# A change to a kernel

A Trainium2 kernel in raw Bass. Each change is traced through the code before it is run; then its result is given, and at the end why.

## The inputs

From the reference program:

~~~python
kernel_name = 'mk_dlrm_tower_d1_rec_r8_9b7a50'
~~~

The reference program's inputs, by name, type and shape:

~~~text
r_bottom_mlp_out: float32 [2048, 128]
ids: int32 [2048, 27]
tbl_0: float32 [1250, 128]
tbl_1: float32 [1250, 128]
tbl_2: float32 [125000, 128]
tbl_3: float32 [1250, 128]
tbl_4: float32 [1000, 128]
tbl_5: float32 [1250, 128]
tbl_6: float32 [12500, 128]
tbl_7: float32 [1000, 128]
tbl_8: float32 [1250, 128]
tbl_9: float32 [1000, 128]
tbl_10: float32 [1250, 128]
tbl_11: float32 [1000, 128]
tbl_12: float32 [1000, 128]
tbl_13: float32 [1250, 128]
tbl_14: float32 [1250, 128]
tbl_15: float32 [1000, 128]
tbl_16: float32 [1250, 128]
tbl_17: float32 [12500, 128]
tbl_18: float32 [12500, 128]
tbl_19: float32 [12500, 128]
tbl_20: float32 [1000, 128]
tbl_21: float32 [1250, 128]
tbl_22: float32 [12500, 128]
tbl_23: float32 [1250, 128]
tbl_24: float32 [1000, 128]
tbl_25: float32 [12500, 128]
tbl_26: float32 [12500, 128]
W_top1: float32 [607, 512]
b_top1: float32 [512]
W_top2: float32 [512, 256]
b_top2: float32 [256]
W_top3: float32 [256, 1]
~~~

## The kernel

This version passes the check below. Parts that the changes do not touch are left out, as marked.

~~~python
from contextlib import ExitStack
import concourse.bass as bass
from concourse import mybir
F32 = mybir.dt.float32
F32R = mybir.dt.float32r
I32 = mybir.dt.int32
U32 = mybir.dt.uint32
ALU = mybir.AluOpType
ACT = mybir.ActivationFunctionType
P = 128
QUADS = 4
QS = P // QUADS
HALF = 2 * P
BANK = 512
BANKS = 5
SELECTED = 10
SPAN = 8
RING = 5
TILE_SLOTS = 2
ID_SLOTS = 10
STAGE_OF = [0, 1, 2, 3, 0, 1, 2, 3, 0, 1]
def table_chunks(rows):
    chunks = -(-rows // P)
# ... lines 24 to 26 left out
def dlrm_tower(nc, bottom, ids, sel_ids, gather_tables, select_tables, w_top1, b_top1, w_top2, b_top2, w_top3, out):
    B, D = bottom.shape
    NGA, NSEL = len(gather_tables), len(select_tables)
    NF = NGA + NSEL
    HALVES = B // HALF
    TILES = 2 * HALVES
    PAIRS = NF * (NF - 1) // 2
    H1, H2 = w_top1.shape[1], w_top2.shape[1]
    M1, M2 = H1 // P, H2 // P
    QN = HALF // QUADS
    assert D == P and w_top1.shape[0] == D + PAIRS + D and NF < QS and M1 == 4 and M2 == 2
    NG = NF - 1
    PAIR_ROWS = [min(P, PAIRS - a) for a in range(0, PAIRS, P)]
    CH = len(PAIR_ROWS)
    X_ORDER = [CH] + list(reversed(range(CH)))
    ONES = PAIR_ROWS[-1]
    X_ROWS = PAIR_ROWS[:-1] + [ONES + 1, D]
    PACKS = []
    for f in range(1, NF):
        k, g = f * (f - 1) // 2, 0
        while g < f:
            n = min(f - g, P - k % P)
            PACKS.append((f, g, n, k // P, k % P))
# ... lines 50 to 59 stand in the diff
    shapes = sorted({t.shape[0] for t in select_tables})
    FOURS = []
    for rows in shapes:
        of_shape = [i for i in range(NSEL) if select_tables[i].shape[0] == rows]
# ... lines 64 to 66 left out
    CHUNKS = [table_chunks(t.shape[0])[1] for t in select_tables]
    CHUNK_AT = [sum(CHUNKS[:i]) for i in range(NSEL)]
    TWOS = [(four[a:a + 2], k, chunks) for four, k, chunks in FOURS for a in range(0, len(four), 2)]
    TWOS = TWOS[:1] + TWOS[-1:] + TWOS[1:-2] + [([i], k, chunks) for four, k, chunks in TWOS[-2:-1] for i in four]
# ... lines 71 to 76 left out
    SETS = [TWOS] + [FOURS] * (HALVES - 1)
    ONEHOTS = [[(j, c) for j, (_, _, chunks) in enumerate(sets) for c in range(chunks)] for sets in SETS]
    OH_AT = [sum(len(one) for one in ONEHOTS[:h]) for h in range(HALVES + 1)]
    ROW_IDS = sorted({c for _, _, c in FOURS})
    ROW_AT = {c: sum(x for x in ROW_IDS if x < c) for c in ROW_IDS}
    GRAMS = P // QUADS // SPAN
    TWO = QUADS // 2
    SIDE = P // 2
    ROWS = SIDE + TWO * NF
    COLS = TWO * NG
    def rows_behind(h, j):
        if h:
            return {len(FOURS) - 2: range(NGR - 1), len(FOURS) - 1: range(NGR - 1, NGR)}.get(j, range(0))
# ... lines 90 to 101 stand in the diff
        claim(*key)
        signal(*key)
    def take_select(h, j):
        for b in range(-(-len(SETS[h][j][0]) // 2)):
            claim("select", h, j, b)
    def take_rows(t, groups=range(NGR)):
# ... lines 108 to 124 stand in the diff
            take_rows(t, [g])
    take_gram(0)
    take_gram(1)
    take_select(1, 0)
    take_rows(2)
    take_select(1, 1)
    take_select(1, 2)
# ... lines 132 to 154 stand in the diff
    out_v = out.rearrange("(m s t b) one -> t m s (b one)", s=QUADS, t=2, b=QS)
    grams = nc.dram_tensor("grams", [TILES, QUADS, NF, NG, QS], F32, kind="Internal").ap()
    with ExitStack() as ctx:
        def sb(name, shape, dt=F32):
            return ctx.enter_context(nc.sbuf_tensor(name, shape, dt))
        def sem(name):
            return ctx.enter_context(nc.semaphore(name))
        ident = sb("ident", [P, P])
# ... lines 163 to 165 left out
        onehot = sb("onehot", [P, RING, 4 * HALF], F32R)
        tab_hi = sb("tab_hi", [P, sum(CHUNKS), D], F32R)
        tab_lo = sb("tab_lo", [P, sum(CHUNKS), D], F32R)
        emb = sb("emb", [P, TILE_SLOTS, NGA, D])
        embT = sb("embT", [P, 2, P, NF])
        inter = sb("inter", [P, COLS, QS])
        misc = sb("misc", [P, (CH + 1) * HALF])
        with nc.sbuf_tensor("raw_hi", [P, M1 + 2, HALF], F32) as raw_hi, nc.sbuf_tensor("raw_lo", [P, M1 + 2, HALF], F32) as raw_lo:
# ... lines 174 to 200 stand in the diff
        row_idf = ctx.enter_context(nc.psum_tensor("row_idf", [P, sum(ROW_IDS)], F32))
        gram = ctx.enter_context(nc.psum_tensor("gram", [P, 2, SPAN, SIDE], F32))
        hi_banks = gram[:, :, :, :].rearrange("p n q c -> p n (q c)")
        ids_loaded = [sem("ids_loaded_first"), sem("ids_loaded_second"), sem("ids_loaded_rest")]
        ids_bc_first = [sem(f"ids_bc_first_{j}") for j in range(len(TWOS))]
        ids_bc_loaded = [sem(f"ids_bc_loaded_{j}") for j in range(len(FOURS))]
        row_id_ready = sem("row_id_ready")
# ... lines 208 to 213 left out
        piece_hi = sem("piece_hi")
        w1_loaded = [sem(f"w1_loaded_{c}") for c in range(CH + 1)]
        w2_loaded = sem("w2_loaded")
        w1_bot_summed = sem("w1_bot_summed")
        w1_hi_ready = sem("w1_hi_ready")
        w1_split = sem("w1_split")
        ones_ready = sem("ones_ready")
# ... lines 221 to 226 stand in the diff
        onehot_used = sem("onehot_used")
        filled = sem("filled")
        freed = [sem(f"freed_{b}") for b in range(BANKS)]
        grammed = sem("grammed")
# ... lines 231 to 236 stand in the diff
        bot_loaded = sem("bot_loaded")
        bottom_hi_ready = sem("bottom_hi_ready")
        y_stored = sem("y_stored")
        block = ctx.enter_context(nc.Block())
        def bank(*key):
            return work[:, use[key][0], :]
        def is_filled(eng, *key):
            eng.wait_ge(filled, fill[key])
        def is_freed(eng, *key):
            eng.wait_ge(freed[use[key][0]], use[key][1] + 1)
        def freeing(*key):
            return freed[use[key][0]]
        def by_tile(*key):
            return bank(*key)[:, 0:HALF].rearrange("d (s t b) -> d t s b", s=QUADS, t=2)
        def load_packs_of_tile(eng, t, packs, loaded):
            at = t % 2 * QUADS
            for f, g, n, c, k in packs:
                eng.dma_start(packed[k:k + n, c, at * QS:(at + QUADS) * QS].rearrange("k (s n) -> k s n", s=QUADS),
                              grams[t, :, f, g:g + n, :].rearrange("s k n -> k s n")).then_inc(loaded[c], 16)
        def store_quads(eng, t, quads):
            for q in quads:
                row, col = q // TWO * SIDE + q % TWO * NF, q % TWO * NG
# ... lines 259 to 265 left out
        def _(sp):
# ... lines 267 to 275 left out
            for n, i in enumerate(TABLE_ORDER):
# ... lines 277 to 284 left out
                k, chunks = table_chunks(select_tables[i].shape[0])
# ... lines 286 to 300 left out
            for j, (four, _, _) in enumerate(FOURS):
                sp.wait_ge(onehot_ready, max(n for n, (two, _) in enumerate(ONEHOTS[0]) if SETS[0][two][0][0] in four) + 1)
                load_ids(1, j)
                if j == 0:
                    load_w1(X_ORDER[CH])
                    sp.dma_start(raw_w2[:, 1, :, :], w_top2.rearrange("(c p) n -> p c n", p=P)).then_inc(w2_loaded, 16)
            sp.wait_ge(table_hi, NSEL)
            sp.wait_ge(table_lo, len(PIECES))
            sp.dma_start(bot[:, :, :], bottom_v[0]).then_inc(bot_loaded, 16)
            for h in range(HALVES):
                if 0 < h < HALVES - 1:
# ... lines 312 to 332 stand in the diff
                    sp.wait_ge(ones_ready, 1)
                if h + 1 < HALVES:
                    load_packs(sp, h, PACKS, packs_loaded)
                else:
                    load_packs_of_tile(sp, 2 * h + 1, SP_PACKS, packs_loaded)
            is_freed(sp, "y", 0)
            sp.dma_start(out_v[0], y_rows[0:HALVES, :].rearrange("m (s b) -> m s b", s=QUADS)).then_inc(y_stored, 16)
            sp.wait_ge(y_stored, 32)
        @block.gpsimd
        def _(pool):
# ... lines 343 to 348 left out
            for t in range(TILES):
# ... lines 350 to 353 left out
                for g, features in enumerate(GROUPS):
                    if t >= TILE_SLOTS:
                        is_filled(pool, "rows", t - TILE_SLOTS, g)
                    for f in features:
                        pool.indirect_dma_start(
                            out=emb[:, t % TILE_SLOTS, f, :], out_offset=None, in_=gather_tables[f],
                            in_offset=bass.IndirectOffsetOnAxis(ap=ids_all[:, t % ID_SLOTS, f:f + 1].bitcast(U32), axis=0),
# ... lines 361 to 367 stand in the diff
        def _(pe):
            def take_bank(*key):
                b, n = use[key]
                if n:
                    pe.wait_ge(freed[b], n)
                return work[:, b, :]
            def select(h, j):
                four, k, chunks = SETS[h][j]
                banks = [take_bank("select", h, j, b) for b in range(-(-len(four) // 2))]
                for c in range(chunks):
                    at = OH_AT[h] + ONEHOTS[h].index((j, c))
                    pe.wait_ge(onehot_ready, at + 1)
                    for i, f in enumerate(four):
                        if h == 0 and c == 0:
                            pe.wait_ge(table_hi, TABLE_ORDER.index(f) + 1)
                        if h == 0 and c % PIECE == 0:
                            pe.wait_ge(table_lo, PIECE_AT[TABLE_ORDER.index(f), c] + 1)
                        out = banks[i // 2][:, i % 2 * HALF:(i % 2 + 1) * HALF]
                        for part in (tab_hi, tab_lo):
                            mm = nc.tensor.matmul(out, part[0:k, CHUNK_AT[f] + c, :], onehot[0:k, at % RING, i * HALF:(i + 1) * HALF],
                                                  start=(c == 0 and i % 2 == 0 and part is tab_hi),
                                                  stop=(c == chunks - 1 and part is tab_lo), skip_group_check=True)
                    mm.then_inc(onehot_used, 1)
            def rows(t, groups):
                for g in groups:
                    features = GROUPS[g]
                    pe.wait_ge(gathered[t % TILE_SLOTS][g], (t // TILE_SLOTS + 1) * 16 * len(features))
                    out = take_bank("rows", t, g)
                    for j, f in enumerate(features):
                        last = nc.tensor.transpose(out[:, j * P:(j + 1) * P], emb[:, t % TILE_SLOTS, f, :], ident[:, :])
                    last.then_inc(filled, 1)
            def products(t, us):
                for b, n in enumerate(upto["gram", t]):
                    pe.wait_ge(freed[b], n)
                for u in us:
                    n = t * GRAMS + u
                    if n >= 2:
                        pe.wait_ge(extracted, n - 1)
                    for q in range(SPAN):
                        a = (u * SPAN + q) * QUADS
                        for side in range(2):
                            two = tile_embT(t)[:, a + side * TWO:a + (side + 1) * TWO, :]
                            last = nc.tensor.matmul(gram[side * SIDE:side * SIDE + TWO * NF, n % 2, q, 0:COLS], two.rearrange("d s f -> d (s f)"),
                                                    two[:, :, 0:NG], start=True, stop=True)
                    last.then_inc(grammed, 1)
            def bottom_rows(h):
                pe.wait_ge(bot_loaded, (h + 1) * 16)
                out = take_bank("bottom", h)
# ... lines 416 to 460 stand in the diff
                select(0, j)
                for t, g in FIRST_ROWS[j]:
                    rows(t, [g])
            products(0, range(GRAMS))
            select(1, 0)
            products(1, range(GRAMS))
            rows(2, range(NGR))
            select(1, 1)
            select(1, 2)
            products(2, range(GRAMS))
# ... lines 471 to 497 stand in the diff
            is_filled(eng, "rows", t, g)
            copy(tile_embT(t)[:, :, f:f + k],
                 bank("rows", t, g)[:, 0:k * P].rearrange("d (f n) -> d n f", n=P)).then_inc(freeing("rows", t, g), 1)
        @block.vector
        def _(dve):
            dve.memset(ident[:, :], 0.0).then_inc(ident_zeroed, 1)
# ... lines 504 to 506 left out
            def split_piece(p):
                n, a, count = PIECES[p]
                i = TABLE_ORDER[n]
                rows = slice(CHUNK_AT[i] + a, CHUNK_AT[i] + a + count)
# ... lines 511 to 513 left out
            def one_hot(h, n):
                j, c = ONEHOTS[h][n]
                four, k, chunks = SETS[h][j]
                at = OH_AT[h] + n
# ... lines 518 to 527 left out
            def sum_w1_bottom():
                dve.wait_ge(w1_loaded[CH], 32)
                nc.vector.tensor_tensor(raw_w1[:, 1, CH, :], raw_w1[:, 1, CH, :], raw_w1[:, 0, CH, :], ALU.add).then_inc(w1_bot_summed, 1)
            def split_w1(c):
                k = X_ROWS[c]
                dve.wait_ge(w1_hi_ready, X_ORDER.index(c) + 1)
                nc.vector.tensor_tensor(w1_lo[0:k, c, :], raw_w1[0:k, 1, c, :], w1_hi[0:k, c, :].bitcast(F32), ALU.subtract).then_inc(w1_split, 1)
            def split_w2():
# ... lines 536 to 571 stand in the diff
                    for i in SETS[0][j][0]:
                        split_piece(PIECE_AT[TABLE_ORDER.index(i), c // PIECE * PIECE])
            for n in range(len(ONEHOTS[1])):
                if n == RING:
                    sum_w1_bottom()
                if n == 8 + RING:
# ... lines 578 to 580 left out
                    dve.wait_ge(table_hi, NSEL)
                    dve.memset(packed[ONES // QS * QS:ONES + 1, CH - 1, :], 1.0).then_inc(ones_ready, 1)
                one_hot(1, n)
            split_bottom(0)
# ... lines 585 to 605 stand in the diff
                n, a, count = PIECES[p]
                act.wait_ge(table_staged[STAGE_OF[n]], 32 * STAGE_OF[:n + 1].count(STAGE_OF[n]))
                if p >= 2:
                    act.wait_ge(table_lo, p - 1)
                nc.scalar.copy(hi_banks[0:K, p % 2, 0:count * D].bitcast(F32R), stage[STAGE_OF[n]][0:K, a * D:(a + count) * D]).then_inc(piece_hi, 1)
            def round_table(n):
                i = TABLE_ORDER[n]
                rows = slice(CHUNK_AT[i], CHUNK_AT[i] + CHUNKS[i])
                nc.scalar.copy(tab_hi[0:K, rows, :].rearrange("p c d -> p (c d)"), stage[STAGE_OF[n]][0:K, 0:CHUNKS[i] * D]).then_inc(table_hi, 1)
            def round_first(j):
                for p in PIECES_OF[j][:2]:
                    round_piece(p)
                round_table(PIECES[PIECES_OF[j][0]][0])
            def round_others(j):
                if len(TWOS[j][0]) > 1:
# ... lines 621 to 630 stand in the diff
                    act.wait_ge(w1_bot_summed, 1)
                else:
                    act.wait_ge(w1_loaded[c], 32 if c == CH - 1 else 16)
                nc.scalar.copy(w1_hi[0:k, c, :], raw_w1[0:k, 1, c, :]).then_inc(w1_hi_ready, 1)
            def round_w2():
                act.wait_ge(w2_loaded, 16)
                nc.scalar.copy(w2_hi[:, :, :].rearrange("p c n -> p (c n)"), raw_w2[:, 1, :, :].rearrange("p c n -> p (c n)")).then_inc(w2_hi_ready, 1)
            def select_out(h, j):
                four, k, chunks = SETS[h][j]
                act.wait_ge(onehot_used, OH_AT[h] + max(x for x, one in enumerate(ONEHOTS[h]) if one[0] == j) + 1)
                for b in range(-(-len(four) // 2)):
                    two = four[2 * b:2 * b + 2]
                    f, n = NGA + two[0], len(two)
                    chosen = bank("select", h, j, b)[:, 0:n * HALF].rearrange("d (f i p) -> d i p f", f=n, p=P)
                    if h == 1:
                        nc.scalar.copy(tile_embT(2)[:, :, f:f + n], chosen[:, 0, :, :])
                        nc.scalar.copy(tile_embT(3)[:, :, f:f + n], chosen[:, 1, :, :]).then_inc(freeing("select", h, j, b), 1)
                    else:
                        nc.scalar.copy(embT[:, :, :, f:f + n], chosen).then_inc(freeing("select", h, j, b), 1)
            def extract(t, u):
                n = t * GRAMS + u
                act.wait_ge(grammed, n + 1)
                if t:
                    act.wait_ge(stored, 16 * QUADS * t)
                nc.scalar.copy(inter[0:ROWS, :, u * SPAN:(u + 1) * SPAN],
# ... lines 656 to 662 stand in the diff
                    k = X_ROWS[c]
                    act.wait_ge(packs_loaded[c], 16 * PACKS_OF[c] * (h + 1))
# ... lines 665 to 687 stand in the diff
            def rows_all(t):
                for g in range(NGR):
                    rows_out(act, nc.scalar.copy, t, g)
            def extract_all(t):
                for u in range(GRAMS):
                    extract(t, u)
            round_first(0)
            round_others(0)
            round_first(1)
            for j in range(len(TWOS)):
                if j + 1 < len(TWOS):
                    round_others(j + 1)
# ... lines 700 to 707 stand in the diff
            for c in X_ORDER:
                round_w1(c)
            round_w2()
# ... lines 711 to 714 left out
            select_out(1, 2)
            extract_all(2)
            round_bottom(0)
# ... lines 718 to 751 stand in the diff
            act.dma_start(out_v[1], y_rows[HALVES:, :].rearrange("m (s b) -> m s b", s=QUADS)).then_inc(y_stored, 16)
NF = 27
D = 128
def kernel(**inputs):
# ... lines 756 to 761 left out
    def take(name, a):
        a = _np.ascontiguousarray(a)
        arrays[f"in_{name}"] = a
        return nc.dram_tensor(f"in_{name}", a.shape, _mybir.dt.from_np(a.dtype), kind="ExternalInput").ap()
# ... lines 766 to 771 left out
    at = [D + a * (a - 1) // 2 + b for a, b in pairs]
# ... lines 773 to 785 left out
~~~

## The check

Each version is built for the chip and then run in the instruction-level simulator with its race detector on. The run must end, and the outputs must be finite and agree with the reference within bounds. A version can fail by a data race, a semaphore race, a deadlock, NaN or inf, wrong values, a read of memory that it has not written, or a refusal by the build. The simulator fills memory that was never written with NaN and refuses most reads of bytes that still belong to an earlier tile.

## Change 1, to the kernel above

~~~diff
--- before.py
+++ after.py
@@ -50,10 +50,11 @@
             k, g = k + n, g + n
     PACKS.sort(key=lambda pack: -pack[3])
     PACKS_OF = [len([pack for pack in PACKS if pack[3] == c]) for c in range(CH)]
-    POOL_PACKS = PACKS[5::6]
+    POOL_PACKS = PACKS[2::5]
     SP_PACKS, ACT_PACKS = [[pack for pack in PACKS if pack not in POOL_PACKS][n::2] for n in range(2)]
-    EARLY_PACKS = [PACKS[n::2] for n in range(2)]
-    POOL_PACKS_OF, EARLY_POOL_OF = [[len([pack for pack in packs if pack[3] == c]) for c in range(CH)] for packs in (POOL_PACKS, EARLY_PACKS[1])]
+    EARLY_POOL, EARLY_ACT = PACKS[1::4], PACKS[3::8]
+    EARLY_SP = [pack for pack in PACKS if pack not in EARLY_POOL + EARLY_ACT]
+    POOL_PACKS_OF, EARLY_POOL_OF = [[len([pack for pack in packs if pack[3] == c]) for c in range(CH)] for packs in (POOL_PACKS, EARLY_POOL)]
     assert CH == 3
     NGR = -(-NGA // 4)
     GROUPS = [list(range(g * NGA // NGR, (g + 1) * NGA // NGR)) for g in range(NGR)]
@@ -90,12 +91,16 @@
         return range(0)
     FIRST_ROWS = [[], [(0, 0)], [(0, 1), (0, 2)], [(0, 3), (0, 4)], [(1, 0), (1, 1)], [(1, 2), (1, 3), (1, 4)]]
     assert len(TWOS) == len(FIRST_ROWS) and NGR == 5 and len(FOURS) == 3 and HALVES > 3
+    TAIL = TILES - 3
+    LAST_ROWS = [range(0, 2), range(2, NGR - 1), range(NGR - 1, NGR)]
     SET_START = [four[0] for four, _, _ in TWOS]
-    use, fill, used, upto = {}, {}, [0] * BANKS, {}
+    use, fill, used, upto, embedded = {}, {}, [0] * BANKS, {}, [0] * BANKS
     def claim(*key):
         n = use["next"] = use.get("next", -1) + 1
         use[key] = (n % BANKS, used[n % BANKS])
         used[n % BANKS] += 1
+        if key[0] in ("select", "rows"):
+            embedded[n % BANKS] = used[n % BANKS]
     def signal(*key):
         fill[key] = len(fill) + 1
     def take(*key):
@@ -108,17 +113,7 @@
         for g in groups:
             take("rows", t, g)
     def take_gram(t):
-        upto["gram", t] = list(used)
-    def take_mlp(h, *layers):
-        for layer in layers:
-            for m in range({"mlp1": 2, "mlp2": M2, "mlp3": 1}[layer]):
-                take(layer, h, m)
-    def claim_mlp1(h):
-        for m in range(2):
-            claim("mlp1", h, m)
-    def signal_mlp1(h):
-        for m in range(2):
-            signal("mlp1", h, m)
+        upto["gram", t] = list(embedded)
     for j in range(len(TWOS)):
         take_select(0, j)
         for t, g in FIRST_ROWS[j]:
@@ -132,23 +127,48 @@
     take_gram(2)
     take("bottom", 0)
     take_rows(3)
+    take("mlp1", 0)
+    take("mlp1", 1)
+    take("turn", 0)
     take_gram(3)
-    take_mlp(0, "mlp1")
-    take("bottom", 1)
+    take("mlp2", 0)
     for h in range(2, HALVES):
-        for j in range(len(SETS[h])):
-            take_select(h, j)
-            take_rows(2 * h, rows_behind(h, j))
-        take("bottom", h)
+        b, a, last = 2 * h - 3, 2 * h - 2, h + 1 == HALVES
+        take_select(h, 0)
+        take_select(h, 1)
+        take_rows(2 * h, rows_behind(h, 1))
+        take("turn", b)
+        take_select(h, 2)
+        take_rows(2 * h, rows_behind(h, 2))
+        take("mlp2", b)
+        take("bottom", h - 1)
         take_gram(2 * h)
-        take_mlp(h - 2, "mlp2", "mlp3")
-        take_rows(2 * h + 1)
-        take_gram(2 * h + 1)
-        take_mlp(h - 1, "mlp1")
-    claim_mlp1(HALVES - 1)
-    take_mlp(HALVES - 2, "mlp2", "mlp3")
-    signal_mlp1(HALVES - 1)
-    take_mlp(HALVES - 1, "mlp2", "mlp3")
+        if last:
+            take("mlp1", a)
+            take("bottom", h)
+            take_rows(2 * h + 1, LAST_ROWS[0])
+            take("turn", a)
+            take_rows(2 * h + 1, LAST_ROWS[1])
+            take("mlp2", a)
+            take_rows(2 * h + 1, LAST_ROWS[2])
+            take_gram(2 * h + 1)
+        else:
+            take_rows(2 * h + 1)
+            take("mlp1", a)
+            take("mlp1", a + 1)
+            take("turn", a)
+            take_gram(2 * h + 1)
+            take("mlp2", a)
+    take("mlp1", TILES - 3)
+    take("turn", TILES - 3)
+    take("mlp1", TILES - 2)
+    take("mlp2", TILES - 3)
+    claim("mlp1", TILES - 1)
+    take("turn", TILES - 2)
+    take("mlp2", TILES - 2)
+    signal("mlp1", TILES - 1)
+    take("turn", TILES - 1)
+    take("mlp2", TILES - 1)
     take("y", 0)
     ids_v = ids.rearrange("(n p) f -> p n f", p=P)
     bottom_v = bottom.rearrange("(m b p) d -> m p b d", b=HALF // P, p=P)
@@ -174,27 +194,38 @@
             pass
         with nc.sbuf_tensor("embT_third", [P, P, NF], F32) as embT_third:
             pass
-        with (nc.sbuf_tensor("raw_x", [P, 2, M1 + 2, HALF], F32), nc.sbuf_tensor("raw_h2", [P, M2, HALF], F32), nc.sbuf_tensor("raw_w1", [P, 2, CH + 1, H1], F32) as raw_w1,
+        with (nc.sbuf_tensor("raw_x", [P, 2, M1 + 2, HALF], F32), nc.sbuf_tensor("raw_bc", [P, 2, H2], F32), nc.sbuf_tensor("raw_w1", [P, 2, CH + 1, H1], F32) as raw_w1,
               nc.sbuf_tensor("raw_w2", [P, 2, M1, H2], F32) as raw_w2):
             pass
         x_hi = sb("x_hi", [P, M1 + 2, HALF], F32R)
         x_lo = sb("x_lo", [P, M1 + 2, HALF], F32R)
-        h2 = sb("h2", [P, M2, HALF])
+        b2_bc = sb("b2_bc", [P, H2])
+        w3_bc = sb("w3_bc", [P, H2])
         w1_hi = sb("w1_hi", [P, CH + 1, H1], F32R)
         w1_lo = sb("w1_lo", [P, CH + 1, H1], F32R)
         w2_hi = sb("w2_hi", [P, M1, H2], F32R)
         w2_lo = sb("w2_lo", [P, M1, H2], F32R)
-        small = sb("small", [P, 2 * M2])
-        w3, b2 = small[:, 0:M2], small[:, M2:2 * M2]
-        assert P * NF <= 2 * (M1 + 2) * HALF + M2 * HALF
+        assert P * NF <= 2 * (M1 + 2) * HALF + 2 * H2
         y = row_id[:, 0:TILES].bitcast(F32)
         y_rows = misc[0:TILES, CH * HALF:CH * HALF + P]
         packed = misc[:, 0:CH * HALF].rearrange("p (c n) -> p c n", c=CH)
         bot = misc[:, CH * HALF:(CH + 1) * HALF].rearrange("p (b d) -> p b d", d=D)
-        PAIRS_AT, ODD_AT, H1_AT = 2, M1 + 1, [3, 4, 1, 2]
+        BOTTOM_AT, PAIRS_AT, H1_AT = 0, 1, M1
         stage = [misc, inter[:, :, :].rearrange("p c n -> p (c n)")] + [raw[:, 1:, :].rearrange("p c n -> p (c n)") for raw in (raw_hi, raw_lo)]
         assert max(CHUNKS) * D <= min(COLS * QS, (M1 + 1) * HALF) and D * (HALF // P) == HALF and CH == 3 and len(TABLE_ORDER) == len(STAGE_OF)
         assert all(CHUNKS[i] * D <= (CH + 1) * HALF for n, i in enumerate(TABLE_ORDER) if STAGE_OF[n] == 0)
+        def h1_raw(t):
+            return emb[:, 0, (t - TAIL) * M1:(t - TAIL + 1) * M1, :].rearrange("p c d -> p (c d)") if t >= TAIL else raw_hi[:, H1_AT:, :].rearrange("p c n -> p (c n)")
+        def h1_hi(t):
+            return onehot[:, t - TAIL, 0:H1] if t >= TAIL else x_hi[:, H1_AT:, :].rearrange("p c n -> p (c n)")
+        def h1_lo(t):
+            return onehot[:, t - TAIL, H1:2 * H1] if t >= TAIL else x_lo[:, H1_AT:, :].rearrange("p c n -> p (c n)")
+        def scaled(t):
+            return emb[:, 0, 3 * M1 + (t - TAIL - 1) * M2:3 * M1 + (t - TAIL) * M2, :].rearrange("p c d -> p (c d)") if t > TAIL else raw_lo[:, H1_AT, :]
+        def bottom_hi(h):
+            return onehot[:, RING - 1, 0:HALF] if h + 1 == HALVES else x_hi[:, BOTTOM_AT, :]
+        def bottom_lo(h):
+            return onehot[:, RING - 1, HALF:2 * HALF] if h + 1 == HALVES else x_lo[:, BOTTOM_AT, :]
         def tile_embT(t):
             return embT_third if t == 2 else embT[:, 0 if t == 3 else t % 2, :, :]
         work = ctx.enter_context(nc.psum_tensor("work", [P, BANKS, BANK], F32))
@@ -221,6 +252,7 @@
         w2_hi_ready = sem("w2_hi_ready")
         w2_split = sem("w2_split")
         h1_hi_ready = sem("h1_hi_ready")
+        y_ready = sem("y_ready")
         weights_loaded = sem("weights_loaded")
         gathered = [[sem(f"gathered_{t}_{g}") for g in range(NGR)] for t in range(TILE_SLOTS)]
         onehot_ready = sem("onehot_ready")
@@ -231,6 +263,8 @@
         extracted = sem("extracted")
         stored = sem("stored")
         packs_loaded = [sem(f"packs_loaded_{c}") for c in range(CH)]
+        packs_early_pool = [sem(f"packs_early_pool_{c}") for c in range(CH)]
+        packs_early = [sem(f"packs_early_{c}") for c in range(CH)]
         packs_pool = [sem(f"packs_pool_{c}") for c in range(CH)]
         packed_hi_ready = sem("packed_hi_ready")
         packed_split = sem("packed_split")
@@ -312,21 +346,20 @@
                     sp.wait_ge(onehot_ready, OH_AT[h + 1])
                     for j in range(len(FOURS)):
                         load_ids(h + 1, j)
+                if h:
+                    is_filled(sp, "bottom", h - 1)
+                    sp.dma_start(bot[:, :, :], bottom_v[h]).then_inc(bot_loaded, 16)
                 store(2 * h)
                 if 2 * h + 2 == TILES - ID_SLOTS:
                     is_filled(sp, "rows", 2 * h + 1, NGR - 1)
                     sp.dma_start(ids_all[:, 0:2 * h + 2, :], ids_v[:, ID_SLOTS:, :]).then_inc(ids_loaded[2], 16)
-                if 0 < h < HALVES - 1:
-                    n = h if h > 1 else 0
-                    is_filled(sp, "bottom", n)
-                    sp.dma_start(bot[:, :, :], bottom_v[n + 1]).then_inc(bot_loaded, 16)
+                if h == 1:
+                    for row, wide in ((b_top2, b2_bc), (w_top3.rearrange("n one -> (n one)"), w3_bc)):
+                        sp.dma_start(wide[:, :], row.rearrange("(o n) -> o n", o=1).to_broadcast([P, H2])).then_inc(weights_loaded, 16)
                 if h + 1 == HALVES:
                     sp.wait_ge(packed_split, CH * h)
-                    load_packs_of_tile(sp, 2 * h, EARLY_PACKS[0], packs_loaded)
+                    load_packs_of_tile(sp, 2 * h, EARLY_SP, packs_early)
                 store(2 * h + 1)
-                if h == 1:
-                    is_filled(sp, "bottom", 1)
-                    sp.dma_start(bot[:, :, :], bottom_v[2]).then_inc(bot_loaded, 16)
                 if 0 < h < HALVES - 1:
                     sp.wait_ge(packed_split, CH * h)
                 elif h == 0:
@@ -361,7 +394,7 @@
                         ).then_inc(gathered[t % TILE_SLOTS][g], 16)
             pool.wait_ge(packed_split, CH * (HALVES - 1))
             pool.wait_ge(stored, 16 * QUADS * (TILES - 1))
-            load_packs_of_tile(pool, TILES - 2, EARLY_PACKS[1], packs_pool)
+            load_packs_of_tile(pool, TILES - 2, EARLY_POOL, packs_early_pool)
             pool.wait_ge(stored, 16 * QUADS * TILES)
             load_packs_of_tile(pool, TILES - 1, POOL_PACKS, packs_pool)
         @block.tensor
@@ -416,45 +449,40 @@
                 for b in range(HALF // P):
                     last = nc.tensor.transpose(out[:, b * P:(b + 1) * P], bot[:, b, :], ident[:, :])
                 last.then_inc(filled, 1)
-            def mlp1(h, chunks=X_ORDER):
-                if h == 0:
+            def mlp1(t, chunks=X_ORDER):
+                h, side = t // 2, slice(t % 2 * P, (t % 2 + 1) * P)
+                if t == 0:
                     pe.wait_ge(w1_split, CH + 1)
-                blocks = [(take_bank if X_ORDER[0] in chunks else bank)("mlp1", h, m // 2)[:, m % 2 * HALF:(m % 2 + 1) * HALF] for m in range(M1)]
+                out = (take_bank if X_ORDER[0] in chunks else bank)("mlp1", t)
                 for c in chunks:
-                    n = X_ORDER.index(c)
-                    k, at = X_ROWS[c], h % 2 * ODD_AT if c == CH else PAIRS_AT + c
+                    n, k = X_ORDER.index(c), X_ROWS[c]
                     if c == CH:
                         is_freed(pe, "bottom", h)
+                        hi, lo = bottom_hi(h)[:, side], bottom_lo(h)[:, side]
                     else:
-                        pe.wait_ge(packed_split, h * CH + n)
-                    for m, out in enumerate(blocks):
-                        cols = slice(m * P, (m + 1) * P)
-                        nc.tensor.matmul(out, w1_hi[0:k, c, cols], x_hi[0:k, at, :], start=(n == 0 and m % 2 == 0), stop=False, skip_group_check=True)
-                        nc.tensor.matmul(out, w1_hi[0:k, c, cols], x_lo[0:k, at, :], start=False, stop=False, skip_group_check=True)
-                        last = nc.tensor.matmul(out, w1_lo[0:k, c, cols], x_hi[0:k, at, :], start=False, stop=(n == CH), skip_group_check=True)
-                        if n == CH and m % 2:
-                            last.then_inc(filled, 1)
-            def mlp2(h):
-                if h == 0:
-                    pe.wait_ge(weights_loaded, 16 * 2)
+                        pe.wait_ge(packed_split, h * CH + n if h + 1 < HALVES else (h + t % 2) * CH + n)
+                        hi, lo = x_hi[0:k, PAIRS_AT + c, side], x_lo[0:k, PAIRS_AT + c, side]
+                    nc.tensor.matmul(out, hi, w1_hi[0:k, c, :], start=(n == 0), stop=False, skip_group_check=True)
+                    nc.tensor.matmul(out, hi, w1_lo[0:k, c, :], start=False, stop=False, skip_group_check=True)
+                    last = nc.tensor.matmul(out, lo, w1_hi[0:k, c, :], start=False, stop=(n == CH), skip_group_check=True)
+                if X_ORDER[-1] in chunks:
+                    last.then_inc(filled, 1)
+            def turn(t):
+                is_freed(pe, "mlp1", t)
+                out = take_bank("turn", t)
+                for c in range(M1):
+                    last = nc.tensor.transpose(out[:, c * P:(c + 1) * P], h1_raw(t)[:, c * P:(c + 1) * P], ident[:, :])
+                last.then_inc(filled, 1)
+            def mlp2(t):
+                if t == 0:
                     pe.wait_ge(w2_split, 1)
-                for m in range(M2):
-                    out = take_bank("mlp2", h, m)[:, 0:HALF]
-                    for c in range(M1):
-                        if m == 0:
-                            is_freed(pe, "mlp1", h, c // 2)
-                        cols, at = slice(m * P, (m + 1) * P), H1_AT[c]
-                        nc.tensor.matmul(out, w2_hi[:, c, cols], x_hi[:, at, :], start=(c == 0), stop=False)
-                        nc.tensor.matmul(out, w2_hi[:, c, cols], x_lo[:, at, :], start=False, stop=False)
-                        last = nc.tensor.matmul(out, w2_lo[:, c, cols], x_hi[:, at, :], start=False, stop=(c == M1 - 1))
-                    last.then_inc(filled, 1)
-            def mlp3(h):
-                out = take_bank("mlp3", h, 0)
-                for c in range(M2):
-                    is_freed(pe, "mlp2", h, c)
-                    for t in range(HALF // P):
-                        last = nc.tensor.matmul(out[:, t:t + 1], h2[:, c, t * P:(t + 1) * P], w3[:, c:c + 1],
-                                                start=(c == 0 and t == 0), stop=(c == M2 - 1), skip_group_check=True)
+                out = take_bank("mlp2", t)[:, 0:H2]
+                is_freed(pe, "turn", t)
+                for c in range(M1):
+                    hi, lo = h1_hi(t)[:, c * P:(c + 1) * P], h1_lo(t)[:, c * P:(c + 1) * P]
+                    nc.tensor.matmul(out, hi, w2_hi[:, c, :], start=(c == 0), stop=False)
+                    nc.tensor.matmul(out, hi, w2_lo[:, c, :], start=False, stop=False)
+                    last = nc.tensor.matmul(out, lo, w2_hi[:, c, :], start=False, stop=(c == M1 - 1))
                 last.then_inc(filled, 1)
             pe.wait_ge(ident_ready, 1)
             for j in range(len(TWOS)):
@@ -471,27 +499,49 @@
             bottom_rows(0)
             rows(3, range(NGR))
             mlp1(0)
+            mlp1(1)
+            turn(0)
             products(3, range(GRAMS))
-            bottom_rows(1)
+            mlp2(0)
             for h in range(2, HALVES):
-                for j in range(len(FOURS)):
-                    select(h, j)
-                    rows(2 * h, rows_behind(h, j))
-                bottom_rows(h)
-                mlp2(h - 2)
+                b, a = 2 * h - 3, 2 * h - 2
+                select(h, 0)
+                select(h, 1)
+                rows(2 * h, rows_behind(h, 1))
+                turn(b)
+                select(h, 2)
+                rows(2 * h, rows_behind(h, 2))
+                mlp2(b)
+                bottom_rows(h - 1)
                 products(2 * h, range(GRAMS))
-                mlp3(h - 2)
-                rows(2 * h + 1, range(NGR))
-                mlp1(h - 1)
-                products(2 * h + 1, range(GRAMS))
-            mlp1(HALVES - 1, X_ORDER[:1])
-            mlp2(HALVES - 2)
-            mlp3(HALVES - 2)
-            mlp1(HALVES - 1, X_ORDER[1:])
-            mlp2(HALVES - 1)
-            mlp3(HALVES - 1)
+                if h + 1 < HALVES:
+                    rows(2 * h + 1, range(NGR))
+                    mlp1(a)
+                    mlp1(a + 1)
+                    turn(a)
+                    products(2 * h + 1, range(GRAMS))
+                    mlp2(a)
+            mlp1(TILES - 4)
+            bottom_rows(HALVES - 1)
+            rows(TILES - 1, LAST_ROWS[0])
+            turn(TILES - 4)
+            rows(TILES - 1, LAST_ROWS[1])
+            mlp2(TILES - 4)
+            rows(TILES - 1, LAST_ROWS[2])
+            products(TILES - 1, range(GRAMS))
+            mlp1(TILES - 3)
+            mlp1(TILES - 1, X_ORDER[:1])
+            turn(TILES - 3)
+            mlp1(TILES - 2)
+            mlp2(TILES - 3)
+            turn(TILES - 2)
+            mlp1(TILES - 1, X_ORDER[1:2])
+            mlp2(TILES - 2)
+            mlp1(TILES - 1, X_ORDER[2:])
+            turn(TILES - 1)
+            mlp2(TILES - 1)
             out = take_bank("y", 0)
-            is_freed(pe, "mlp3", HALVES - 1, 0)
+            pe.wait_ge(y_ready, TILES)
             nc.tensor.transpose(out[0:TILES, 0:P], y, ident[:, :]).then_inc(filled, 1)
         def rows_out(eng, copy, t, g):
             f, k = GROUPS[g][0], len(GROUPS[g])
@@ -536,36 +586,55 @@
                 dve.wait_ge(w2_hi_ready, 1)
                 nc.vector.tensor_tensor(w2_lo[:, :, :].rearrange("p c n -> p (c n)"), raw_w2[:, 1, :, :].rearrange("p c n -> p (c n)"),
                                         w2_hi[:, :, :].bitcast(F32).rearrange("p c n -> p (c n)"), ALU.subtract).then_inc(w2_split, 1)
-            def split_h1(h):
-                for b in range(M1 // 2):
-                    at = H1_AT[2 * b]
-                    dve.wait_ge(h1_hi_ready, h * (M1 // 2) + b + 1)
-                    nc.vector.scalar_tensor_tensor(out=x_lo[:, at:at + 2, :].rearrange("p m n -> p (m n)"), in0=bank("mlp1", h, b), scalar=0.0,
-                                                   in1=x_hi[:, at:at + 2, :].bitcast(F32).rearrange("p m n -> p (m n)"),
-                                                   op0=ALU.max, op1=ALU.subtract).then_inc(freeing("mlp1", h, b), 1)
-            def relu2_last():
-                h = HALVES - 2
-                for m in range(M2):
-                    is_filled(dve, "mlp2", h, m)
-                    nc.vector.tensor_scalar(h2[:, m, :], bank("mlp2", h, m)[:, 0:HALF], b2[:, m:m + 1], 0.0, ALU.add, ALU.max).then_inc(freeing("mlp2", h, m), 1)
-            def round_last(c):
-                h, k = HALVES - 1, X_ROWS[c]
-                is_filled(dve, "mlp2", h - 1, M2 - 1)
-                dve.wait_ge(packs_loaded[c], 16 * (PACKS_OF[c] * (h + 2) - POOL_PACKS_OF[c] - EARLY_POOL_OF[c]))
-                dve.wait_ge(packs_pool[c], 16 * (POOL_PACKS_OF[c] + EARLY_POOL_OF[c]))
-                nc.vector.tensor_copy(x_hi[0:k, PAIRS_AT + c, :], packed[0:k, c, :]).then_inc(packed_hi_ready, 1)
+            def split_h1(t):
+                dve.wait_ge(h1_hi_ready, t + 1)
+                if 0 < t < TAIL:
+                    dve.wait_ge(y_ready, t)
+                nc.vector.tensor_tensor(h1_lo(t), bank("turn", t), h1_hi(t).bitcast(F32), ALU.subtract).then_inc(freeing("turn", t), 1)
+            def add_b2(t):
+                if t == 0:
+                    dve.wait_ge(weights_loaded, 16 * 2)
+                if t:
+                    dve.wait_ge(y_ready, t)
+                is_filled(dve, "mlp2", t)
+                nc.vector.tensor_tensor(scaled(t), bank("mlp2", t)[:, 0:H2], b2_bc[:, :], ALU.add).then_inc(freeing("mlp2", t), 1)
+            def result(t):
+                at = t % 2 * HALVES + t // 2
+                is_freed(dve, "mlp2", t)
+                nc.vector.scalar_tensor_tensor(out=scaled(t), in0=scaled(t), scalar=0.0, in1=w3_bc[:, :], op0=ALU.max, op1=ALU.mult,
+                                               accum_out=y[:, at:at + 1]).then_inc(y_ready, 1)
+            def round_last(t, c):
+                side, k = slice(t % 2 * P, (t % 2 + 1) * P), X_ROWS[c]
+                is_filled(dve, "mlp1", t - 2)
+                if t + 1 < TILES:
+                    dve.wait_ge(packs_early[c], 16 * (PACKS_OF[c] - EARLY_POOL_OF[c]))
+                    dve.wait_ge(packs_early_pool[c], 16 * EARLY_POOL_OF[c])
+                else:
+                    dve.wait_ge(packs_loaded[c], 16 * (PACKS_OF[c] * HALVES - POOL_PACKS_OF[c]))
+                    dve.wait_ge(packs_pool[c], 16 * POOL_PACKS_OF[c])
+                nc.vector.tensor_copy(x_hi[0:k, PAIRS_AT + c, side], packed[0:k, c, side]).then_inc(packed_hi_ready, 1)
+            def relu_last(t):
+                is_filled(dve, "mlp1", t)
+                nc.vector.tensor_scalar(h1_raw(t), bank("mlp1", t), 0.0, None, ALU.max).then_inc(freeing("mlp1", t), 1)
+            def round_h1_last(t):
+                is_filled(dve, "turn", t)
+                nc.vector.tensor_copy(h1_hi(t), bank("turn", t)).then_inc(h1_hi_ready, 1)
+            def split_packed_last(t, chunks):
+                side = slice(t % 2 * P, (t % 2 + 1) * P)
+                for c in chunks:
+                    n, k = X_ORDER[1:].index(c), X_ROWS[c]
+                    round_last(t, c)
+                    dve.wait_ge(packed_hi_ready, (HALVES - 1 + t % 2) * CH + n + 1)
+                    nc.vector.tensor_tensor(x_lo[0:k, PAIRS_AT + c, side], packed[0:k, c, side], x_hi[0:k, PAIRS_AT + c, side].bitcast(F32), ALU.subtract).then_inc(packed_split, 1)
             def split_packed(h):
                 for n, c in enumerate(X_ORDER[1:]):
-                    if h + 1 == HALVES:
-                        round_last(c)
                     k = X_ROWS[c]
                     dve.wait_ge(packed_hi_ready, h * CH + n + 1)
                     nc.vector.tensor_tensor(x_lo[0:k, PAIRS_AT + c, :], packed[0:k, c, :], x_hi[0:k, PAIRS_AT + c, :].bitcast(F32), ALU.subtract).then_inc(packed_split, 1)
             def split_bottom(h):
-                at = h % 2 * ODD_AT
                 dve.wait_ge(bottom_hi_ready, h + 1)
-                nc.vector.tensor_tensor(x_lo[:, at, :].rearrange("d (t s b) -> d t s b", t=2, s=QUADS), by_tile("bottom", h),
-                                        x_hi[:, at, :].bitcast(F32).rearrange("d (t s b) -> d t s b", t=2, s=QUADS), ALU.subtract).then_inc(freeing("bottom", h), 1)
+                nc.vector.tensor_tensor(bottom_lo(h).rearrange("d (t s b) -> d t s b", t=2, s=QUADS), by_tile("bottom", h),
+                                        bottom_hi(h).bitcast(F32).rearrange("d (t s b) -> d t s b", t=2, s=QUADS), ALU.subtract).then_inc(freeing("bottom", h), 1)
             for n, (j, c) in enumerate(ONEHOTS[0]):
                 one_hot(0, n)
                 if c % PIECE == PIECE - 1 or c == SETS[0][j][2] - 1:
@@ -585,21 +654,44 @@
             split_packed(0)
             for g in range(1, NGR, 2):
                 rows_out(dve, nc.vector.tensor_copy, 3, g)
+            split_h1(0)
             for h in range(2, HALVES):
+                b, a = 2 * h - 3, 2 * h - 2
                 for n in range(len(ONEHOTS[h])):
                     if n == RING:
-                        if h == 2:
-                            split_bottom(1)
-                        split_h1(h - 2)
+                        add_b2(b - 1)
                     one_hot(h, n)
-                split_bottom(h)
+                result(b - 1)
+                split_h1(b)
+                split_bottom(h - 1)
                 split_packed(h - 1)
-                for g in range(1, NGR, 2):
-                    rows_out(dve, nc.vector.tensor_copy, 2 * h + 1, g)
-            split_h1(HALVES - 2)
-            relu2_last()
-            split_packed(HALVES - 1)
-            split_h1(HALVES - 1)
+                add_b2(b)
+                result(b)
+                if h + 1 < HALVES:
+                    for g in range(1, NGR, 2):
+                        rows_out(dve, nc.vector.tensor_copy, 2 * h + 1, g)
+                    split_h1(a)
+            split_bottom(HALVES - 1)
+            rows_out(dve, nc.vector.tensor_copy, TILES - 1, 1)
+            split_h1(TILES - 4)
+            rows_out(dve, nc.vector.tensor_copy, TILES - 1, 3)
+            add_b2(TILES - 4)
+            result(TILES - 4)
+            split_packed_last(TILES - 2, X_ORDER[1:])
+            relu_last(TILES - 3)
+            round_h1_last(TILES - 3)
+            split_h1(TILES - 3)
+            relu_last(TILES - 2)
+            add_b2(TILES - 3)
+            result(TILES - 3)
+            split_packed_last(TILES - 1, X_ORDER[1:2])
+            split_h1(TILES - 2)
+            split_packed_last(TILES - 1, X_ORDER[2:])
+            add_b2(TILES - 2)
+            result(TILES - 2)
+            split_h1(TILES - 1)
+            add_b2(TILES - 1)
+            result(TILES - 1)
         @block.scalar
         def _(act):
             def round_piece(p):
@@ -621,10 +713,6 @@
                     round_table(PIECES[PIECES_OF[j][-1]][0])
                 for p in PIECES_OF[j][2:]:
                     round_piece(p)
-            def load_small():
-                with nc.allow_non_contiguous_dma(reason="a few hundred elements"):
-                    act.dma_start(w3[:, :], w_top3.rearrange("(c p) one -> p (c one)", p=P)).then_inc(weights_loaded, 16)
-                    act.dma_start(b2[:, :], b_top2.rearrange("(c p) -> p c", p=P)).then_inc(weights_loaded, 16)
             def round_w1(c):
                 k = X_ROWS[c]
                 if c == CH:
@@ -656,7 +744,7 @@
                                gram[0:ROWS, n % 2, :, 0:COLS].rearrange("f q g -> f g q")).then_inc(extracted, 1)
             def round_packed(h):
                 if h:
-                    is_filled(act, "mlp2", h - 1, M2 - 1)
+                    is_filled(act, "mlp1", 2 * h - 1)
                 else:
                     act.wait_ge(ones_ready, 1)
                 for c in X_ORDER[1:]:
@@ -665,23 +753,17 @@
                     nc.scalar.copy(x_hi[0:k, PAIRS_AT + c, :], packed[0:k, c, :]).then_inc(packed_hi_ready, 1)
             def round_bottom(h):
                 is_filled(act, "bottom", h)
-                if h > 1:
-                    is_filled(act, "mlp1", h - 2, 1)
-                nc.scalar.copy(x_hi[:, h % 2 * ODD_AT, :].rearrange("d (t s b) -> d t s b", t=2, s=QUADS), by_tile("bottom", h)).then_inc(bottom_hi_ready, 1)
-            def relu1(h):
-                for b in range(M1 // 2):
-                    at = H1_AT[2 * b]
-                    is_filled(act, "mlp1", h, b)
-                    nc.scalar.activation(x_hi[:, at:at + 2, :].rearrange("p m n -> p (m n)"), bank("mlp1", h, b), ACT.Relu).then_inc(h1_hi_ready, 1)
-            def relu2(h, ms=range(M2)):
-                if h == 0:
-                    act.wait_ge(weights_loaded, 16 * 2)
-                for m in ms:
-                    is_filled(act, "mlp2", h, m)
-                    nc.scalar.activation(h2[:, m, :], bank("mlp2", h, m)[:, 0:HALF], ACT.Relu, bias=b2[:, m:m + 1]).then_inc(freeing("mlp2", h, m), 1)
-            def result(h):
-                is_filled(act, "mlp3", h, 0)
-                nc.scalar.copy(y.rearrange("p (t m) -> p t m", t=2)[:, :, h], bank("mlp3", h, 0)[:, 0:HALF // P]).then_inc(freeing("mlp3", h, 0), 1)
+                if 0 < h < HALVES - 1:
+                    is_filled(act, "mlp1", 2 * h - 1)
+                nc.scalar.copy(bottom_hi(h).rearrange("d (t s b) -> d t s b", t=2, s=QUADS), by_tile("bottom", h)).then_inc(bottom_hi_ready, 1)
+            def relu1(t):
+                if 0 < t < TAIL:
+                    is_filled(act, "mlp2", t - 1)
+                is_filled(act, "mlp1", t)
+                nc.scalar.activation(h1_raw(t), bank("mlp1", t), ACT.Relu).then_inc(freeing("mlp1", t), 1)
+            def round_h1(t):
+                is_filled(act, "turn", t)
+                nc.scalar.copy(h1_hi(t), bank("turn", t)).then_inc(h1_hi_ready, 1)
             def rows_even(t):
                 for g in range(0, NGR, 2):
                     rows_out(act, nc.scalar.copy, t, g)
@@ -700,8 +782,6 @@
                 select_out(0, j)
                 if j + 2 < len(TWOS):
                     round_first(j + 2)
-                elif j + 2 == len(TWOS):
-                    load_small()
                 for t, g in FIRST_ROWS[j]:
                     rows_out(act, nc.scalar.copy, t, g)
             extract_all(0)
@@ -718,34 +798,46 @@
             round_packed(0)
             rows_even(3)
             relu1(0)
+            round_h1(0)
             extract_all(3)
-            round_bottom(1)
             for h in range(2, HALVES):
+                b, a = 2 * h - 3, 2 * h - 2
                 act.wait_ge(grammed, 2 * h * GRAMS)
-                for j in range(len(FOURS)):
-                    select_out(h, j)
-                    for g in rows_behind(h, j):
-                        rows_out(act, nc.scalar.copy, 2 * h, g)
-                round_bottom(h)
+                relu1(b)
+                select_out(h, 0)
+                select_out(h, 1)
+                for g in rows_behind(h, 1):
+                    rows_out(act, nc.scalar.copy, 2 * h, g)
+                round_h1(b)
+                select_out(h, 2)
+                for g in rows_behind(h, 2):
+                    rows_out(act, nc.scalar.copy, 2 * h, g)
+                round_bottom(h - 1)
                 round_packed(h - 1)
-                for u in range(GRAMS):
-                    extract(2 * h, u)
-                    if u < M2:
-                        relu2(h - 2, [u])
-                result(h - 2)
-                rows_even(2 * h + 1)
-                relu1(h - 1)
-                extract_all(2 * h + 1)
+                extract_all(2 * h)
+                if h + 1 < HALVES:
+                    rows_even(2 * h + 1)
+                    relu1(a)
+                    round_h1(a)
+                    extract_all(2 * h + 1)
             last = HALVES - 1
+            relu1(TILES - 4)
+            round_bottom(last)
+            rows_out(act, nc.scalar.copy, TILES - 1, 0)
+            round_h1(TILES - 4)
+            rows_out(act, nc.scalar.copy, TILES - 1, 2)
+            rows_out(act, nc.scalar.copy, TILES - 1, 4)
+            act.wait_ge(packed_split, CH * last)
+            act.wait_ge(stored, 16 * QUADS * (TILES - 1))
+            load_packs_of_tile(act, TILES - 2, EARLY_ACT, packs_early)
+            extract_all(TILES - 1)
             act.wait_ge(extracted, TILES * GRAMS)
             store_quads(act, TILES - 1, range(TWO, QUADS))
-            act.wait_ge(packed_split, CH * last)
             act.wait_ge(stored, 16 * QUADS * TILES)
             load_packs_of_tile(act, TILES - 1, ACT_PACKS, packs_loaded)
-            result(last - 1)
-            relu1(last)
-            relu2(last)
-            result(last)
+            round_h1(TILES - 2)
+            relu1(TILES - 1)
+            round_h1(TILES - 1)
             is_filled(act, "y", 0)
             nc.scalar.copy(y_rows, bank("y", 0)[0:TILES, 0:P]).then_inc(freeing("y", 0), 1)
             is_freed(act, "y", 0)
~~~

### Trace

**Step 1. Inventory, in diff order.**
- Pack lists: Pool, SP and ACT shares change. `EARLY_POOL`, `EARLY_ACT`, `EARLY_SP` replace the two-way early split.
- - Claims: `embedded` stores each bank's `used` at its last select or rows claim. `take_gram` copies it. The MLP claims become per tile (`mlp1`, `turn`, `mlp2`).
- SBUF: `h2` and `small` go, `b2_bc` and `w3_bc` arrive. `h1_raw`, `h1_hi`, `h1_lo`, `scaled`, `bottom_hi`, `bottom_lo` alias raw, x, `onehot` and `emb`.
- Semaphores: `y_ready`, `packs_early`, `packs_early_pool`.
- SP: bottom loads move, weight broadcasts are added at h == 1, and the early packs change.
- Pool: the early share uses its own semaphore.
- PE: batch-major `mlp1`, a `turn` transpose, `mlp2`, and a new tail order.
- DVE: `split_h1`, `add_b2`, `result`, and the tail helpers.
- ACT: `relu1`, `round_h1`, new order, `load_small` removed.

**Step 2. Do the fill numbers match PE's order?** First trip: the claims go bottom 0, rows 3, mlp1 0, mlp1 1, turn 0, mlp2 0, and PE issues the same. Middle trip, h=3: b=3, a=4. Claims are select 0, select 1, rows g0-3, turn 3, select 2, g4, mlp2 3, bottom 2, rows 7, mlp1 4, mlp1 5, turn 4, mlp2 4. PE agrees. In the last trip mlp1 T-4, bottom, g0-1, turn, g2-3, mlp2, g4 agree. In the tail PE begins mlp1 T-1 early, but its increment comes only with `X_ORDER[2:]`, after mlp2 T-2, where `signal("mlp1", TILES - 1)` stands.

**Step 3. Is the early bank of mlp1 T-1 free?** From the last trip's mlp1 T-4 as 0: bottom 1, g0 2, g1 3, turn 4, g2 5, g3 6, mlp2 7, g4 8, mlp1 T-3 9, turn T-3 10, mlp1 T-2 11, mlp2 T-3 12, mlp1 T-1 13. Claim 13 shares its bank with 8 (g4), which ACT frees. Claims 9 to 12 use the other four banks. y is 18, the bank of 13, freed by `relu1(TILES - 1)`. PE passes that bank once.

**Step 4. Can the banks deadlock in a middle trip?** A select set has four or fewer features, so ten features over three sets give five banks. With select 0's first bank as 0, its predecessors are: 0 after the previous g4, 1 after mlp1 a', 2 after mlp1 b, 3 after turn a', 4 after mlp2 a'. ACT frees 2 with `relu1(b)`, before any `select_out`. That relu needs mlp2 a', which PE issued before select. Use 4 is freed by `add_b2(b - 1)` at n == RING, reached after five one-hots whose ring slots need only the previous half's selects. `turn(b)` follows a select 1 bank, and select 2 follows g0 onward, all freed by ACT before `round_h1(b)`. So one-hots behind select 2 need no later DVE work. mlp2 b then needs `split_h1(b)`, after the one-hots. Rows g3 of 2h+1 reuse mlp2 b's bank, and DVE does `add_b2(b)` before those rows. No cycle.

**Step 5. Does the tail deadlock?** ACT: relu T-4, bottom, g0, `round_h1`, g2, g4. DVE: bottom, g1, `split_h1`, g3. PE g3 follows the bottom bank, mlp2 T-4 follows g0, g4 follows g1. All are available. ACT's early load needs tile T-2 stored. SP stores it after ACT's `extract_all(2h)`, which is earlier. `split_packed_last(TILES - 2)` needs mlp1 T-4 filled and the early packs. PE's `mlp1(TILES - 3)` waits only on the prior half's splits, and `turn(TILES - 3)` on `relu_last`. ACT issues the T-1 packs before `round_h1(TILES - 2)`, and DVE takes chunk 2 of T-1 before `split_h1(TILES - 2)`. The orders fit.

**Step 6. Weaker product waits.** `embedded` stores `used` at the last select or rows claim of a bank, so `freed >= n` still covers every write into `tile_embT`. MLP banks are not read by products. Nothing is lost.

**Step 7. h1_raw over h1_hi.** `raw_hi` and `x_hi` share a base, so both are slots 4 and 5, 512 floats. relu1(t) waits for mlp2 t-1. `round_h1` overwrites it only after `is_filled(act, "turn", t)`, when the transposes have read it. The low half: `scaled(t)` lies on `x_lo` slot 4. `add_b2` waits for mlp2 t, and the next `split_h1` waits `y_ready >= t`. t=0 has no prior user in this role. Pair slots are 1 to 3 and bottom is 0, so they stay apart.

**Step 8. Broadcast weights against embT_third.** embT_third holds 128*27 = 3456 floats. x_hi and x_lo take 3072, so it reaches 384 floats into `b2_bc` and `w3_bc`. Could the DMA land under tile 2's products? SP at h=1 first waits for bottom 0 filled. That is issued after `products(2)` on PE, and the Trainium skill's TensorE page says matmuls complete in program order. `add_b2(0)` waits 32 on `weights_loaded`, both loads in full.

**Step 9. Tail buffers.** `h1_raw` uses emb feature slots 0 to 11, `scaled` 12 to 15, of NGA=17 in slot 0. Tile T-2 was its last gather, and rows T-2 precede mlp1 T-3. T-1 gathers into slot 1. `onehot` entries 0 to 2 and 4 are written after bottom or turn fills that follow the last select. Its dtype is F32R, as the matmul partners need. `scaled(T-3)` stays in `raw_lo`, after mlp2 T-3.

**Step 10. Packs.** 1 mod 4 and 3 mod 8 are disjoint, so SP, ACT and Pool cover each pack once. Waits: `PACKS_OF - EARLY_POOL_OF` and `EARLY_POOL_OF` early. Last, `PACKS_OF * HALVES - POOL_PACKS_OF`, matching HALVES-1 full loads plus SP and ACT. All waits take complete totals, so mixed queues on one semaphore do no harm. The wait for `stored` inside SP's `store` is in left-out lines. Pool and ACT wait for it in print.

**Step 11. x sides.** `round_last(t)` waits for mlp1 t-2, the last reader of that side. `packed_hi_ready` and `packed_split` reach (HALVES-1)*3 before the tail. T-2 adds 3, T-1 three more, and PE waits `(h + t % 2) * CH + n`. Mid-loop, `round_packed(h)` and `round_bottom(h)` wait for mlp1 2h-1, both sides read.

**Step 12. h1_hi_ready from two engines.** T-3 comes from DVE and T-2 from ACT. ACT's needs turn T-2, which PE issues after mlp2 T-3, which needs `split_h1(TILES - 3)`. The order is fixed.

**Step 13. Bottom loads.** Load h waits for bottom h-1 filled, and `bot_loaded` rises once per half. bottom_rows(h-1) in trip h finds h*16. No load is missing.

**Step 14. Values and legality.** mlp1 gives `hi.T @ w1`, batch by 512, one bank, one start. Turn restores features on partitions and mlp2 gives 256 columns. `max` then `mult` with a summed `accum_out` is relu(x+b2)·w3. Column `t % 2 * HALVES + t // 2` fits `y_rows`. Each vector op has at most one PSUM input. `add_b2` and `result` are separated by `is_freed(dve, "mlp2", t)`. PE waits `y_ready` TILES. `y` lies on `row_id`, whose last readers are in left-out setup lines, and y was already written from h=2 on before.

**Step 15. Weighing.** No fault followed from the printed lines. The riskiest access is `scaled(t)` over `h1_lo`, closed by `dve.wait_ge(y_ready, t)` and the mlp2 fill. The in-place use of `h1_raw` is next, closed by the turn fill. Some doubt remains over the accumulator form and the unseen lines. The forecast is a pass.

Verdict before the run: it passes the check (chance of passing: 83 in 100).

### Result

The version passed the check. It also gave the right result on a Trainium2 chip.

## Why change 1 passed

A near version failed with a semaphore race:

~~~text
SemaphoreRace: Pool (I-1386) increments semaphore 166:packs_pool_2 from 16 to 32 and is not ordered after DVE (I-6008)'s wait for it >= 16, which can be met by Pool (I-1378) (incremented it to 16) and also by this update: on hardware the wait may pass after either.
~~~

From that version to this one:

~~~diff
--- before.py
+++ after.py
@@ -264,4 +264,5 @@
         stored = sem("stored")
         packs_loaded = [sem(f"packs_loaded_{c}") for c in range(CH)]
+        packs_early_pool = [sem(f"packs_early_pool_{c}") for c in range(CH)]
         packs_early = [sem(f"packs_early_{c}") for c in range(CH)]
         packs_pool = [sem(f"packs_pool_{c}") for c in range(CH)]
@@ -394,5 +395,5 @@
             pool.wait_ge(packed_split, CH * (HALVES - 1))
             pool.wait_ge(stored, 16 * QUADS * (TILES - 1))
-            load_packs_of_tile(pool, TILES - 2, EARLY_POOL, packs_pool)
+            load_packs_of_tile(pool, TILES - 2, EARLY_POOL, packs_early_pool)
             pool.wait_ge(stored, 16 * QUADS * TILES)
             load_packs_of_tile(pool, TILES - 1, POOL_PACKS, packs_pool)
@@ -608,8 +609,8 @@
                 if t + 1 < TILES:
                     dve.wait_ge(packs_early[c], 16 * (PACKS_OF[c] - EARLY_POOL_OF[c]))
-                    dve.wait_ge(packs_pool[c], 16 * EARLY_POOL_OF[c])
+                    dve.wait_ge(packs_early_pool[c], 16 * EARLY_POOL_OF[c])
                 else:
                     dve.wait_ge(packs_loaded[c], 16 * (PACKS_OF[c] * HALVES - POOL_PACKS_OF[c]))
-                    dve.wait_ge(packs_pool[c], 16 * (EARLY_POOL_OF[c] + POOL_PACKS_OF[c]))
+                    dve.wait_ge(packs_pool[c], 16 * POOL_PACKS_OF[c])
                 nc.vector.tensor_copy(x_hi[0:k, PAIRS_AT + c, side], packed[0:k, c, side]).then_inc(packed_hi_ready, 1)
             def relu_last(t):
~~~

The pass most easily breaks where Pool loads packs twice: `EARLY_POOL` for tile `TILES - 2`, then `POOL_PACKS` for `TILES - 1`. Between them Pool waits only for `stored` at `16 * QUADS * TILES`. Nothing there waits for DVE to have passed its early wait, or for the early load's increments.

In the near version both loads increment `packs_pool`. For chunk 2, `PACKS` holds four packs, at indices 0 to 3. `PACKS[1::4]` and `PACKS[2::5]` each take one of them. The early load therefore raises `packs_pool_2` to 16 and the last load raises it to 32. DVE's early wait was for 16, which either update can satisfy. That is the message's pair: Pool (I-1386), 16 to 32, against DVE (I-6008), with Pool (I-1378) as the intended increment.

The deciding rule is the one behind the message: an update that can also meet a wait must be ordered after that wait or after the increments that the wait counted. The DMA skill page adds that two DMAs in flight on one semaphore can fill its count before the first has landed.

Here `load_packs_of_tile(pool, TILES - 2, EARLY_POOL, packs_early_pool)` has its own semaphore. Each of the two waits asks for the whole total of its semaphore, `16 * EARLY_POOL_OF[c]` and `16 * POOL_PACKS_OF[c]`, so no later increment exists. The near version on a chip: not run.

The trace in hindsight. Step 10 decided it with "All waits take complete totals", though it never followed Pool's two loads against DVE's waits, and step 15 ranked `scaled(t)` as the riskiest access instead. The phrase is also too wide: `round_packed(h)` waits on `packs_loaded` for `16 * PACKS_OF[c] * (h + 1)`, below that semaphore's final count. Those waits are safe because the next packs are loaded only behind a wait on `packed_split`.

Step 5 is terse where it says that `mlp1(TILES - 3)` "waits only on the prior half's splits". Besides `packed_split` it waits in `take_bank` (claim 9 reuses the bank of claim 4, `turn` of `TILES - 4`, freed by `split_h1(TILES - 4)`) and in `is_freed(pe, "bottom", h)`, freed by `split_bottom(h)`: splits of that half too. Both are met, so its conclusion stands.

Step 4's "give five banks" is true, but the reason given does not carry it: ten features in sets of at most four could also be 4, 3, 3, which takes six banks. The printed `assert len(TWOS) == len(FIRST_ROWS)` rules that out. `FIRST_ROWS` has six entries, while 4, 3, 3 in any order gives seven `TWOS`, and sets of 4, 4, 2 give six `TWOS` and five banks. Steps 10 and 14 leaned on left-out lines for SP's `store` and the readers of `row_id`. The pass settles the accumulator doubt and those unseen lines for this run.

To carry over. When one queue issues two batches of DMAs and the second is held behind neither the consumer's wait for the first nor the first's increments, check that the two batches do not increment the same semaphore.
